# A change to a kernel

A Trainium2 kernel in raw Bass. Each change is traced through the code before it is run; then its result is given, and at the end why.

## The inputs

From the reference program:

~~~python
kernel_name = 'mk_sandwich_d4_jaxref_r8_c25b3a'
~~~

The reference program's inputs, by name, type and shape:

~~~text
L0_attn_x: float32 [1, 2048, 128]
L0_attn_ln1_w: float32 [128]
L0_attn_ln1_b: float32 [128]
L0_attn_ln2_w: float32 [128]
L0_attn_ln2_b: float32 [128]
L0_attn_time_decay: float32 [128]
L0_attn_time_first: float32 [128]
L0_attn_tmk: float32 [128]
L0_attn_tmv: float32 [128]
L0_attn_tmr: float32 [128]
L0_attn_att_kw: float32 [128, 128]
L0_attn_att_vw: float32 [128, 128]
L0_attn_att_rw: float32 [128, 128]
L0_attn_att_ow: float32 [128, 128]
L0_attn_f_tmk: float32 [128]
L0_attn_f_tmr: float32 [128]
L0_attn_f_kw: float32 [512, 128]
L0_attn_f_rw: float32 [128, 128]
L0_attn_f_vw: float32 [128, 512]
L0_ffn_Win: float32 [128, 64]
L0_ffn_bin_: float32 [64]
L0_ffn_W1: float32 [64, 16]
L0_ffn_b1: float32 [64, 16]
L0_ffn_W2: float32 [64, 16]
L0_ffn_b2: float32 [64]
L0_ffn_Wout: float32 [64, 128]
L0_ffn_bout: float32 [128]
L1_attn_wq: float32 [128, 128]
L1_attn_wk: float32 [128, 128]
L1_attn_wv: float32 [128, 128]
L1_attn_wo: float32 [128, 128]
L1_attn_wg1: float32 [128, 8]
L1_attn_wg2: float32 [8, 128]
L1_attn_norm_w: float32 [128]
L1_ffn_k0: bool [256, 512]
L1_ffn_k1: bool [512, 512]
L1_ffn_k2: bool [512, 128]
L1_ffn_s0: float32 []
L1_ffn_s1: float32 []
L1_ffn_s2: float32 []
L2_attn_in_proj_weight: float32 [3072, 128]
L2_attn_in_proj_bias: float32 [3072]
L2_attn_out_proj_weight: float32 [128, 1024]
L2_attn_out_proj_bias: float32 [128]
L2_ffn_router_w: float32 [64, 128]
L2_ffn_e_bias: float32 [64]
L2_ffn_Wg: float32 [64, 128, 64]
L2_ffn_Wu: float32 [64, 128, 64]
L2_ffn_Wd: float32 [64, 64, 128]
L2_ffn_SWg: float32 [128, 128]
L2_ffn_SWu: float32 [128, 128]
L2_ffn_SWd: float32 [128, 128]
L3_attn_in_proj_w: float32 [512, 128]
L3_attn_conv_w: float32 [256, 1, 4]
L3_attn_conv_b: float32 [256]
L3_attn_x_proj_w: float32 [32, 256]
L3_attn_dt_proj_w: float32 [256, 256]
L3_attn_dt_proj_b: float32 [256]
L3_attn_A_log: float32 [256, 16]
L3_attn_D_param: float32 [256]
L3_attn_out_proj_w: float32 [128, 256]
L3_ffn_gate_w: float32 [16, 128]
L3_ffn_gate_bias: float32 [16]
L3_ffn_w1: float32 [16, 64, 128]
L3_ffn_w2: float32 [16, 128, 64]
L3_ffn_w3: float32 [16, 64, 128]
L3_ffn_ws1: float32 [64, 128]
L3_ffn_ws2: float32 [128, 64]
L3_ffn_ws3: float32 [64, 128]
~~~

## The kernel

This version passes the check below. Parts that the changes do not touch are left out, as marked.

~~~python
from contextlib import ExitStack, contextmanager
import concourse.bass as bass
import numpy as np
from concourse import mybir
P = 128
T = 2048
N = 512
CHUNKS = T // N
TILES = N // P
PAD = 4
LEAD = 3
F32 = mybir.dt.float32
F32R = mybir.dt.float32r
BF16 = mybir.dt.bfloat16
U8 = mybir.dt.uint8
ALU = mybir.AluOpType
ACT = mybir.ActivationFunctionType
AX_X = mybir.AxisListType.X
LAYERS = 8
NORMS = ["pre0", "ln1", "ln2", "post0", "pre1", "post1", "pre2", "rms", "post2", "pre3", "post3",
         "pre4", "post4", "pre5", "post5", "pre6", "post6", "pre7", "post7"]
NORM = {name: i for i, name in enumerate(NORMS)}
ACT_SQUARES = [n for n in NORMS if n.startswith("post") or n in ("ln2", "rms")]
POOL_SQUARES = [n for n in NORMS if n not in ACT_SQUARES]
CENTRED = (2, 4, 6)
BIG = 1e30
B_BANKS = (2, 3, 6, 7)
LAYOUT = [
    [("kw", 128), ("vw", 128), ("rw", 128), ("ow", 128), ("frw", 128), ("fkw", 512), ("fvw", 512),
     ("vec", 12)],
    [("win", 128), ("wout", 128), ("w1", 8), ("b1", 8), ("w2", 8), ("bin", 1), ("b2", 1), ("bout", 1)],
    [("wq", 128), ("wk", 128), ("wv", 1024), ("wg1", 8), ("wg2", 128), ("wo", 128), ("norm_w", 1),
     ("head_sum", 1024), ("head_mean", 128)],
    [("s", 3)],
    [("wv", 1024), ("wo", 1024), ("bv", 8), ("bo", 1)],
    [("router", 64), ("bias", 64), ("before", 64)],
# ... lines 37 to 40 left out
AT = []
# ... lines 42 to 47 left out
WIDTH = [sum(w for _, w in cols) for cols in LAYOUT]
PAIR = 3 * 128
DERIVED = 1024
ARENA = [4 * 1024, 4 * 1024]
def cols(c, off=0, n=N):
    return bass.ds(c * N + off, n) if not isinstance(c, int) else slice(c * N + off, c * N + off + n)
class Chain:
    def __init__(self, eng, sem):
        self.eng, self.sem, self.n, self.reg = eng, sem, 0, 0
    def __call__(self, ins):
        ins.then_inc(self.sem, 1)
        self.n += 1
    def wait(self, but=0):
        self.eng.wait_ge(self.sem, self.reg + (self.n - but))
    @contextmanager
    def each(self, count, per):
        start, reg = self.n, self.reg
        with self.eng.Fori(0, count) as i:
            self.reg = reg + i * per
            yield i
        assert self.n - start == per, (self.n - start, per)
        self.reg = reg
        self.n = start + count * per
def y_before(layer):
    return CHUNKS * (1 + sum(k not in CENTRED for k in range(layer)))
def hold(eng, sem, value):
    if not isinstance(value, int) or value > 0:
        eng.wait_ge(sem, value)
        if not isinstance(value, int):
            eng.nop(nofuse=True)
def at_least(eng, sem, value):
    if not isinstance(value, int) or value > 0:
        eng.wait_ge(sem, value)
def sandwich(nc, x, out, weights, bools, moe0, moe1, consts, selectors, rope):
    ctx = ExitStack()
    with ctx:
        def sb(name, shape, dt=F32):
            return ctx.enter_context(nc.sbuf_tensor(name, shape, dt))
        names = """w_loaded bools_loaded sel_loaded consts_loaded x_loaded rope_loaded pair_loaded0 pair_loaded1
# ... lines 87 to 91 left out
            nam_s_bank nam_relu nam_used nam_hi nam_lo_dve nam_lo_pool nam_setup nam_bias_bank nam_bias
            q_bank2 k_bank2 g1_bank g2_bank k2_ready sigq_ready q_used g1_ready gate_ready
            m_ready md_ready me_ready s_ready rs_ready vb_bank vb_used st_ready
            qm_ready qm_used og_ready nrm_ready wo_bank setup2
            f_setup a1_bank a1_relu a2_bank a2_relu a3_bank
            comb_bank comb_ready
            lg_bank lg_ready sc_bank parts_ready ct_bank ct_ready
            g_bank u_bank c_bank sg_ready t_ready hid_ready e_done
            a_ready xs_bank xs_ready conv_ready xa_ready z_bank z_ready dt_bank dt_ready dl_ready du_ready bc_bank bc_read bcp_ready
            bb_bank cb_bank bs_ready da_ready db_ready hs_done hc_ready sum_done
            x_hi_ready x_split gu_hi_ready gu_split d_hi_ready d_split hh_ready hl_ready
            sc_copied qr_ready fx_split a1_split a2_split
            yt_ready yg_ready mo_bank mo_ready sum_ready back_ready""".split()
        s = {n: ctx.enter_context(nc.semaphore(n)) for n in names}
        resid = sb("resid", [P, T])
        mean0 = sb("mean0", [P, T])
        normed = sb("normed", [P, T])
        y = sb("y", [P, T])
        sq = sb("sq", [P, T])
        rstd = sb("rstd", [P, T])
        tmp = sb("tmp", [P, T])
        with nc.sbuf_tensor("g", [P, 13, T + PAD], F32) as g:
# ... lines 114 to 122 left out
        carry = sb("carry", [P, 32])
        ps = ctx.enter_context(nc.psum_tensor("ps", [P, 8, N], F32))
        ident, centring, averaging = (const[:, i * 128:(i + 1) * 128] for i in range(3))
        sel_bc, sel_coef = sel[:, 0:32, :], sel[:, 32:48, :]
        def W(layer, name, a=0, b=None):
            lo, hi = AT[layer][name]
            return arena[layer % 2][:, lo + a:(hi if b is None else lo + b)]
        def derived(layer, a, b):
            return arena[layer % 2][:, WIDTH[layer] + a:WIDTH[layer] + b]
        def G(i, c, off=0, n=N):
            return g[:, i, cols(c, off, n)]
        def turned(a, n_experts):
            per_bank = N // n_experts
            at = (a % per_bank) * n_experts
            return ps[:, 4 + a // per_bank, at:at + n_experts]
        def nam_hidden(j):
            return g[:, j // 4, (j % 4) * N:(j % 4 + 1) * N]
        def nam_parts(j):
            return [parts[:, k + j // 4, (j % 4) * N:(j % 4 + 1) * N] for k in (2, 4)]
        def nam_lo_of(j):
            return "nam_lo_dve" if j % 2 == 0 else "nam_lo_pool"
        def two_of(a, b, k):
            return g[:, a if k % 4 < 2 else b, 2 * (k % 2) * N:2 * (k % 2 + 1) * N].rearrange("p (r n) -> p r n", r=2)
        def H(c):
            return normed[:, cols(c)]
# ... lines 148 to 164 left out
        coef_rows = g[0:96, 4, 0:T].bitcast(BF16).rearrange("p (t n) -> p t n", t=2)
        bc_rows = g[0:96, 12, 0:1536].bitcast(BF16)
        pair_w = [g[:, 7, i * PAIR:(i + 1) * PAIR] for i in range(2)]
        x_hi, x_lo, hid_hi, hid_lo = (parts[:, k, 0:T] for k in (8, 9, 10, 11))
        w_hi = [parts[:, 12, 2 * i * PAIR:(2 * i + 1) * PAIR] for i in range(2)]
        w_lo = [parts[:, 12, (2 * i + 1) * PAIR:2 * (i + 1) * PAIR] for i in range(2)]
        x_tiles = x.rearrange("(c a p) f -> p c a f", a=TILES, p=P)
        out_tiles = out.rearrange("(c a p) f -> p c a f", a=TILES, p=P)
        x_in = g[:, 11:13, 0:1024]
        block = ctx.enter_context(nc.Block())
        @block.sync
        def _(sp):
            for c in range(CHUNKS):
                sp.dma_start(x_in[:, c // 2, (c % 2) * 512:(c % 2 + 1) * 512]
                             .rearrange("p (a f) -> p a f", a=TILES), x_tiles[:, c]).then_inc(s["x_loaded"], 16)
                if c == 0:
                    sp.dma_start(const[:, :], consts[:, :]).then_inc(s["consts_loaded"], 16)
            lo = 0
            for layer in range(LAYERS):
                if layer >= 2:
                    sp.wait_ge(s["centred"], CHUNKS * (layer + 1))
                sp.dma_start(arena[layer % 2][:, 0:WIDTH[layer]],
                             weights[:, lo:lo + WIDTH[layer]]).then_inc(s["w_loaded"], 16)
                sp.wait_ge(s["w_loaded"], 16 * (layer + 1))
                lo += WIDTH[layer]
                if layer == 3:
                    sp.dma_start(kbool_words, bools[:, :]).then_inc(s["bools_loaded"], 16)
                if layer == 4:
                    sp.dma_start(sel[:, :, :], selectors[:, :, :]).then_inc(s["sel_loaded"], 16)
                if layer == 2:
                    sp.dma_start(g[:, 10:12, 0:T], rope[:, :, :]).then_inc(s["rope_loaded"], 16)
                for moe_layer, dram, pairs, first in ((5, moe0, 32, 0), (7, moe1, 8, 33)):
                    if layer != moe_layer:
                        continue
                    if moe_layer == 7:
                        sp.wait_ge(s["yg_ready"], CHUNKS)
                    sp.dma_start(pair_w[1], dram[0, :, :]).then_inc(s["pair_loaded1"], 16)
                    sp.dma_start(pair_w[0], dram[1, :, :]).then_inc(s["pair_loaded0"], 16)
                    with sp.Fori(0, pairs // 2 - 1) as i:
                        for k in (0, 1):
                            sp.wait_ge(s["d_split"], 2 * i + (first + 1 + k))
                            sp.dma_start(pair_w[1 - k], dram[bass.ds(2 * i + 2 + k, 1), :, :]
                                         .rearrange("a p n -> p (a n)"))\
                              .then_inc(s["pair_loaded1" if k == 0 else "pair_loaded0"], 16)
                    sp.wait_ge(s["d_split"], first + pairs - 1)
                    sp.dma_start(pair_w[1], dram[pairs, :, :]).then_inc(s["pair_loaded1"], 16)
            for c in range(CHUNKS):
                sp.wait_ge(s["back_ready"], c + 1)
                sp.dma_start(out_tiles[:, c], g[:, 10, cols(c)].rearrange("p (a f) -> p a f", a=TILES))\
                  .then_inc(s["out_stored"], 16)
            sp.wait_ge(s["out_stored"], 16 * CHUNKS)
        @block.tensor
        def _(pe):
            def mm(o, lhsT, rhs, start=True, stop=True, **kw):
                return nc.tensor.matmul(o, lhsT, rhs, start=start, stop=stop, **kw)
            def centre(base, src, bank, ready="y_ready"):
                for c in range(CHUNKS):
                    pe.wait_ge(s[ready], base + c + 1)
                    mm(ps[:, bank + c, :], centring, src(c)).then_inc(s["centred"], 1)
            def variance(name, bank=4, matrix=averaging):
                by = "sq_act" if name in ACT_SQUARES else "sq_pool"
                k = (ACT_SQUARES if name in ACT_SQUARES else POOL_SQUARES).index(name)
                for c in range(CHUNKS):
                    pe.wait_ge(s[by], k * CHUNKS + c + 1)
                    mm(ps[:, bank + c, :], matrix, sq[:, cols(c)]).then_inc(s["var_ready"], 1)
            def boundary(layer):
                if layer not in CENTRED:
                    centre(y_before(layer), lambda c: y[:, cols(c)], 0)
                if layer == 3:
                    pe.wait_ge(s["comb_ready"], 2)
                variance(f"post{layer}")
                if layer + 1 < LAYERS:
                    variance(f"pre{layer + 1}")
            def h(layer, c):
                pe.wait_ge(s["h_ready"], layer * CHUNKS + c + 1)
            def three_passes(o, w, x, start=True, stop=True):
                mm(o, w[0], x[0], start, False, skip_group_check=True)
                mm(o, w[0], x[1], False, False, skip_group_check=True)
                return mm(o, w[1], x[0], False, stop, skip_group_check=True)
# ... lines 244 to 311 left out
            def spread_v(e, c):
                pe.wait_ge(s["vb_used"], 8 * c + e + 1)
                mm(ps[:, e % 4, :], W(2, "wv", e * 128, e * 128 + 128), H(c)).then_inc(s["vb_bank"], 1)
            def features(c, more):
                for e in range(8):
                    if e < 5 or more:
                        spread_v((e + 3) % 8, c + (e + 3) // 8)
                    pe.wait_ge(s["qm_ready"], 8 * c + e + 5)
                    for r in range(2):
                        last = mm(ps[:, 4 + c, :] if isinstance(c, int) else
                                  ps[:, bass.ds(c + 4, 1), :].rearrange("p a n -> p (a n)"),
                                  W(2, "head_sum", e * 128, e * 128 + 128),
                                  g[:, 2, (2 * (e % 2) + r) * N:(2 * (e % 2) + r + 1) * N],
                                  e == 0 and r == 0, e == 7 and r == 1)
                    last.then_inc(s["qm_used"], 1)
# ... lines 327 to 341 left out
            def in_parts(o, w, x, start=True, stop=True):
                mm(o, w, x[0], start, False)
                return mm(o, w, x[1], False, stop)
            def first(c):
                pe.wait_ge(s["fx_split"], c + 1)
                pe.wait_ge(s["a1_relu"], 4 * c)
                for m in range(4):
                    in_parts(ps[:, m, :], sign0[:, m * 128:m * 128 + 128],
                             (x_hi[:, cols(c)], x_lo[:, cols(c)])).then_inc(s["a1_bank"], 1)
            def tile_of(parts_of, k):
                return [p[:, k * N:(k + 1) * N] for p in parts_of]
# ... lines 353 to 390 left out
            def experts(layer, n_experts, pairs, order, r0):
# ... lines 392 to 403 left out
                pe.wait_ge(s["x_split"], CHUNKS * (order + 1))
                def product(o, slot, at, hi, lo, start=True, stop=True):
                    hi_w, lo_w = w_hi[slot][:, at:at + 128], w_lo[slot][:, at:at + 128]
                    mm(o, hi_w, hi, start, False, skip_group_check=True)
                    mm(o, hi_w, lo, False, False, skip_group_check=True)
                    return mm(o, lo_w, hi, False, stop, skip_group_check=True)
                def turn(n, slot, c, coef=None, down=None):
# ... lines 411 to 417 left out
                    if coef is not None:
                        t, q = coef
                        pe.wait_ge(s["hid_ready"], n)
                        mm(ps[:, 6, :], sel_coef[:, q, :].rearrange("p a n -> p (a n)"),
                           coef_rows[:, t, cols(c)]).then_inc(s["c_bank"], 1)
                def down_product(n, c, slot, start=False, stop=False):
                    if c == 0:
                        pe.wait_ge(s["d_split"], n // 4 + 1 if isinstance(n, int) else down_round[0])
                    pe.wait_ge(s["hl_ready"], n + 1)
                    product(ps[:, c, :], slot, 256, hid_hi[:, cols(c)], hid_lo[:, cols(c)], start, stop)\
                        .then_inc(s["e_done"], 1)
                down_round = [None]
                def round_of(r, slot, coef, before, stop=False):
                    pe.wait_ge(s["gu_split"], r + 1)
                    down_round[0] = r + 1
                    for c in range(CHUNKS):
                        down = (slot, before is None, stop) if c == 3 else before
                        turn(4 * r + c, slot, c, coef, down)
# ... lines 436 to 477 left out
                                  k == 0, k == 1)
                    last.then_inc(s["dt_bank"], 1)
            pe.wait_ge(s["dt_ready"], 2 * CHUNKS)
            for k in range(2):
                last = mm(ps[:, 0, k * 128:k * 128 + 128], W(6, "wout", k * 128, k * 128 + 128), centring)
            last.then_inc(s["mo_bank"], 1)
            pe.wait_ge(s["bcp_ready"], CHUNKS)
            def row(n):
                return sel_bc[:, bass.ds(n, 1), :].rearrange("p a n -> p (a n)")
            def spread_b(k, n, c, step):
                at_least(pe, s["bs_ready"], step - 3)
                mm(ps[:, B_BANKS[k], :], row(n), bc_rows[:, cols(c)]).then_inc(s["bb_bank"], 1)
            def spread_c(nb, n, c, step):
                at_least(pe, s["hc_ready"], step - 1)
                mm(ps[:, 4 + nb, :], row(n + 16), bc_rows[:, cols(c)]).then_inc(s["cb_bank"], 1)
            def sum_n(nb, step, stop=False):
                pe.wait_ge(s["hc_ready"], step + 1)
                for i in range(2):
                    last = mm(ps[:, i, :], ident, tmp[:, (2 * nb + i) * N:(2 * nb + i + 1) * N], False, stop,
                              skip_group_check=True)
                last.then_inc(s["sum_done"], 1)
            for k in range(4):
                spread_b(k, k, 0, k)
            spread_c(0, 0, 0, 0)
            pe.sem_inc(s["sum_done"], 2)
            with pe.Fori(0, CHUNKS) as c:
                def spread_ahead(k, n):
                    spread_b(k, n + 4, c, 16 * c + n + 4)
                    spread_c((k + 1) % 2, n + 1, c, 16 * c + n + 1)
                spread_ahead(0, 0)
                pe.wait_ge(s["mo_ready"], 1)
                pe.wait_ge(s["yt_ready"], 2 * c + 1)
                for i in range(2):
                    mm(ps[:, i, :], diag_d[:, i, :], G(i, c), True, False, skip_group_check=True)
                sum_n(0, 16 * c)
                for k in range(1, 4):
                    spread_ahead(k, k)
                    sum_n(k % 2, 16 * c + k)
                with pe.Fori(1, 3) as m:
                    for k in range(4):
                        spread_ahead(k, 4 * m + k)
                        sum_n(k % 2, 16 * c + 4 * m + k)
                for k in range(4):
                    spread_b(k, k, c + 1, 16 * c + 16 + k)
                    spread_c((k + 1) % 2, 13 + k if k < 3 else 0, c + k // 3, 16 * c + 13 + k)
                    sum_n(k % 2, 16 * c + 12 + k, True)
            pe.wait_ge(s["yt_ready"], 2 * CHUNKS + 1)
            for c in range(CHUNKS):
                pe.wait_ge(s["yg_ready"], c + 1)
                for k in range(2):
                    last = mm(ps[:, c, :], wout_centred[:, k * 128:k * 128 + 128], G(2 + k, c), k == 0, k == 1)
                last.then_inc(s["centred"], 1)
            boundary(6)
            experts(7, 16, 8, 1, 33)
            boundary(7)
            for c in range(CHUNKS):
# ... lines 534 to 539 left out
        def _(act):
            chain = Chain(act, s["act_chain"])
            def f(o, i, func, **kw):
                return nc.scalar.activation(o, i, func, **kw)
            def use_log_exp():
                act.preload_act_table_set("natural_log_exp_and_others")
            def square(name, src, sem, base, **bias):
                k = ACT_SQUARES.index(name)
                for c in range(CHUNKS):
                    act.wait_ge(s[sem], base + c + 1)
                    f(sq[:, cols(c)], src(c), ACT.Square, **bias).then_inc(s["sq_act"], 1)
            def rstd_of(name, eps, bank=4):
                k = NORM[name]
                for c in range(CHUNKS):
                    act.wait_ge(s["var_ready"], k * CHUNKS + c + 1)
                    chain(f(rstd[:, cols(c)], ps[:, bank + c, :], ACT.Ln, bias=eps))
                    chain.wait()
                    f(rstd[:, cols(c)], rstd[:, cols(c)], ACT.Exp, scale=-0.5).then_inc(s["rstd_ready"], 1)
            def boundary(layer):
                square(f"post{layer}", lambda c: ps[:, c, :], "centred", CHUNKS * (layer + 2),
                       **(dict(bias=comb_bias) if layer == 4 else {}))
                rstd_of(f"post{layer}", eps5)
                if layer + 1 < LAYERS:
                    rstd_of(f"pre{layer + 1}", eps5)
            use_log_exp()
            act.wait_ge(s["zeroed"], 1)
            for c in range(CHUNKS):
                act.wait_ge(s["raw_ready"], c + 1)
                f(y[:, cols(c)], ps[:, c, :], ACT.Copy).then_inc(s["y_ready"], 1)
            rstd_of("pre0", eps5, 0)
            rstd_of("ln1", eps5, 0)
            act.wait_ge(s["w_loaded"], 16)
            f(small[:, 15:16], W(0, "vec", 10, 11), ACT.Exp).then_inc(s["decay_ready"], 1)
            for c in range(CHUNKS):
                act.wait_ge(s["k_bank"], c + 1)
                f(G(5, c), ps[:, c, :], ACT.Copy)
                act.wait_ge(s["v_bank"], c + 1)
                f(G(6, c), ps[:, 4 + c, :], ACT.Copy).then_inc(s["kv_ready"], 1)
            for c in range(CHUNKS):
                act.wait_ge(s["r_bank"], c + 1)
                f(G(7, c), ps[:, c, :], ACT.Sigmoid).then_inc(s["sr_ready"], 1)
            use_log_exp()
            for c in range(CHUNKS):
                act.wait_ge(s["d12_ready"], c + 1)
                f(G(11, c), G(11, c), ACT.Exp, bias=small[:, 14:15])
                f(G(12, c), G(12, c), ACT.Exp).then_inc(s["eb_ready"], 1)
                act.wait_ge(s["d34_ready"], c + 1)
                f(G(1, c), G(1, c), ACT.Exp)
                f(G(2, c), G(2, c), ACT.Exp, bias=W(0, "vec", 7, 8)).then_inc(s["ee_ready"], 1)
            for c in range(CHUNKS):
                act.wait_ge(s["den_ready"], c + 1)
                chain(f(y[:, cols(c)], y[:, cols(c)], ACT.Ln))
                chain.wait()
                f(y[:, cols(c)], y[:, cols(c)], ACT.Exp, scale=-1.0).then_inc(s["rd_ready"], 1)
            square("ln2", lambda c: ps[:, 4 + c, :], "centred", CHUNKS)
            rstd_of("ln2", eps5, 0)
# ... lines 596 to 607 left out
            def nam_out(c):
                act.wait_ge(s["nam_used"], 8 * c + 8)
                act.wait_ge(s["nam_bias"], 1)
                f(y[:, cols(c)], ps[:, 4 + c, :], ACT.Identity, bias=nam_bout).then_inc(s["y_ready"], 1)
# ... lines 612 to 622 left out
            for c in range(CHUNKS):
                act.wait_ge(s["k_bank2"], c + 1)
                f(G(0, c), ps[:, c, :], ACT.Copy).then_inc(s["k2_ready"], 1)
                act.wait_ge(s["q_bank2"], c + 1)
                f(G(5, c), ps[:, 4 + c, :], ACT.Sigmoid).then_inc(s["sigq_ready"], 1)
            for c in range(CHUNKS):
                act.wait_ge(s["g1_bank"], c + 1)
                f(tmp[0:8, cols(c)], ps[0:8, c, :], ACT.Copy).then_inc(s["g1_ready"], 1)
            for c in range(CHUNKS):
                act.wait_ge(s["g2_bank"], c + 1)
# ... lines 633 to 647 left out
            def first(c):
                act.wait_ge(s["a1_split"], 4 * c)
                for m in range(4):
                    act.wait_ge(s["a1_bank"], 4 * c + m + 1)
                    f(g[:, 0, m * N:(m + 1) * N], ps[:, m, :], ACT.Relu, scale=scales[:, 0:1])\
                        .then_inc(s["a1_relu"], 1)
            first(0)
            for c in range(CHUNKS):
# ... lines 656 to 666 left out
                act.wait_ge(s["a3_bank"], c + 1)
                f(y[:, cols(c)], ps[:, 7, :], ACT.Copy, scale=scales[:, 2:3]).then_inc(s["y_ready"], 1)
            act.wait_ge(s["comb_bank"], 2)
            f(comb, ps[:, 6, 0:128], ACT.Copy)
            f(comb_bias, ps[:, 5, 0:1], ACT.Copy).then_inc(s["comb_ready"], 1)
            boundary(3)
            boundary(4)
            def experts(layer, n_experts, pairs, order, r0):
                base1, base0 = (0, 0) if layer == 5 else (17, 16)
                for c in range(CHUNKS):
                    act.wait_ge(s["h_ready"], CHUNKS * layer + c + 1)
                    f(x_hi[:, cols(c)], H(c), ACT.Copy).then_inc(s["x_hi_ready"], 1)
                    act.wait_ge(s["lg_bank"], CHUNKS * order + c + 1)
                    f(sc_rows[0:n_experts, cols(c)], ps[0:n_experts, c, :], ACT.Sigmoid).then_inc(s["lg_ready"], 1)
                def gate_up_hi(r, slot, loaded):
                    act.wait_ge(s[f"pair_loaded{slot}"], loaded)
                    at_least(act, s["u_bank"], 4 * r - 4)
                    f(w_hi[slot][:, 0:256], pair_w[slot][:, 0:256], ACT.Copy).then_inc(s["gu_hi_ready"], 1)
                def down_hi(r, slot):
                    at_least(act, s["e_done"], 4 * r - 4)
                    f(w_hi[slot][:, 256:384], pair_w[slot][:, 256:384], ACT.Copy).then_inc(s["d_hi_ready"], 1)
                def silu(n, par):
                    act.wait_ge(s["g_bank"], n + 1)
                    at_least(act, s["t_ready"], n - 1)
                    f(g[:, 5, par * N:(par + 1) * N], ps[:, 4 if par == 0 else 7, :], ACT.Silu)\
                        .then_inc(s["sg_ready"], 1)
                def hidden_hi(n, c):
                    act.wait_ge(s["hid_ready"], n + 1)
                    at_least(act, s["e_done"], n - 3)
                    f(hid_hi[:, cols(c)], g[:, 6, (c % 2) * N:(c % 2 + 1) * N], ACT.Copy).then_inc(s["hh_ready"], 1)
                def round_of(r, slot, following=None):
                    for c in range(CHUNKS):
                        silu(4 * r + c, c % 2)
                        if c or not isinstance(r, int) or r > r0:
                            hidden_hi(4 * r + (c - 1), (c - 1) % 4)
                        if following is not None and c == 0:
                            gate_up_hi(r + 1, 1 - slot, following)
                        if following is not None and c == 3:
                            down_hi(r + 1, 1 - slot)
# ... lines 706 to 712 left out
                for c in range(CHUNKS):
                    act.wait_ge(s["ct_bank"], CHUNKS * order + c + 1)
                    f(coef_rows[:, :, cols(c)], ps[0:96, 4 + c, :].bitcast(BF16).rearrange("p (t n) -> p t n", t=2),
                      ACT.Copy).then_inc(s["ct_ready"], 1)
                round_of(r0 + 1, 0, 16 * (base1 + 2))
                with act.Fori(0, pairs // 2 - 1) as i:
# ... lines 719 to 723 left out
                for c in range(CHUNKS):
                    act.wait_ge(s["e_done"], CHUNKS * (r0 + pairs) + c + 1)
                    f(y[:, cols(c)], ps[:, c, :], ACT.Copy).then_inc(s["y_ready"], 1)
            experts(5, 64, 32, 0, 0)
            boundary(5)
            act.wait_ge(s["w_loaded"], 7 * 16)
            act.wait_ge(s["a_ready"], 1)
            f(neg_a, W(6, "a_log"), ACT.Exp).then_inc(s["a_ready"], 1)
            for c in range(CHUNKS):
                for i in range(2):
                    act.wait_ge(s["xs_bank"], 2 * c + i + 1)
                    f(g[:, 8 + i, cols(c, LEAD)], ps[:, 4 * i + c, :], ACT.Copy).then_inc(s["xs_ready"], 1)
            for c in range(CHUNKS):
                for i in range(2):
# ... lines 738 to 747 left out
                    chain(f(G(8 + i, c), ps[:, 4 * i + c, :], ACT.Abs, bias=W(6, "dt_b", i, i + 1)))
                    chain.wait()
                    chain(f(G(8 + i, c), G(8 + i, c), ACT.Exp, scale=-1.0))
                    chain.wait()
                    f(G(8 + i, c), G(8 + i, c), ACT.Ln, bias=one).then_inc(s["dt_ready"], 1)
            act.wait_ge(s["mo_bank"], 1)
            f(wout_centred, ps[:, 0, 0:256], ACT.Copy).then_inc(s["mo_ready"], 1)
            act.wait_ge(s["dl_ready"], CHUNKS)
            act.wait_ge(s["a_ready"], 3)
            def state_step(c, k, n):
                nb = k % 2
                step = 16 * c + n
                act.wait_ge(s["bb_bank"], step + 1)
                act.wait_ge(s["db_ready"], step + 1)
                f(g[:, 8, k * N:(k + 1) * N], ps[:, B_BANKS[k], :], ACT.Copy).then_inc(s["bs_ready"], 1)
                hold(act, s["hs_done"], step + 1)
                for i in range(2):
                    f(g[:, 9, (2 * nb + i) * N:(2 * nb + i + 1) * N], G(4 + i, c), ACT.Exp,
                      scale=neg_a[:, bass.ds(n + 16 * i, 1)]).then_inc(s["da_ready"], 1)
            def states_2_to_15(c):
                for n in (2, 3):
                    state_step(c, n, n)
                with act.Fori(1, 4) as m:
                    for k in range(4):
                        state_step(c, k, 4 * m + k)
            def sums_out(c):
                hold(act, s["sum_done"], 16 * c + 18)
                for i in range(2):
                    f(G(i, c), ps[:, i, :], ACT.Copy).then_inc(s["yt_ready"], 1)
            act.sem_inc(s["yt_ready"], 1)
            for n in (0, 1):
                state_step(0, n, n)
            with act.Fori(0, CHUNKS - 1) as c:
                states_2_to_15(c)
                for n in (0, 1):
                    state_step(c + 1, n, n)
                sums_out(c)
            states_2_to_15(CHUNKS - 1)
            sums_out(CHUNKS - 1)
            boundary(6)
            experts(7, 16, 8, 1, 33)
            boundary(7)
            for c in range(CHUNKS):
                act.wait_ge(s["raw_ready"], CHUNKS + c + 1)
                f(G(10, c), ps[:, 4 + c, :], ACT.Copy).then_inc(s["back_ready"], 1)
        @block.gpsimd
        def _(pool):
            pv = nc.gpsimd
            def square(name, src, sem, base):
                for c in range(CHUNKS):
                    pool.wait_ge(s[sem], base + c + 1)
                    pv.tensor_tensor(sq[:, cols(c)], src(c), src(c), ALU.mult).then_inc(s["sq_pool"], 1)
            def R(c):
                return resid[:, cols(c)]
            square("pre0", R, "x_ready", 0)
            square("ln1", H, "h_ready", 0)
            def token_shift(base):
                for c in range(CHUNKS):
                    pool.wait_ge(s["h1_ready"], base + c + 1)
                    pv.tensor_tensor(G(1, c), G(0, c, 1), G(0, c, 0), ALU.subtract).then_inc(s["d_ready"], 1)
# ... lines 808 to 816 left out
            def experts(layer, pairs, order, r0):
# ... lines 818 to 821 left out
                def weights_lo(r, slot, a, b, ready, done):
                    pool.wait_ge(s[ready], r + 1)
                    pv.tensor_tensor(w_lo[slot][:, a:b], pair_w[slot][:, a:b], w_hi[slot][:, a:b].bitcast(F32),
                                     ALU.subtract).then_inc(s[done], 1)
                def gate_up_lo(r, slot):
                    weights_lo(r, slot, 0, 256, "gu_hi_ready", "gu_split")
                def down_lo(r, slot):
                    weights_lo(r, slot, 256, 384, "d_hi_ready", "d_split")
                def round_of(r, slot, following=True):
                    for c in range(CHUNKS):
                        if following and c == 1:
                            gate_up_lo(r + 1, 1 - slot)
                        pool.wait_ge(s["hh_ready"], 4 * r + (c + 1))
                        pv.tensor_tensor(hid_lo[:, cols(c)], g[:, 6, (c % 2) * N:(c % 2 + 1) * N],
                                         hid_hi[:, cols(c)].bitcast(F32), ALU.subtract).then_inc(s["hl_ready"], 1)
                    if following:
                        down_lo(r + 1, 1 - slot)
# ... lines 839 to 846 left out
            for layer in range(1, LAYERS):
# ... lines 848 to 879 left out
                if layer == 6:
                    pool.wait_ge(s["du_ready"], CHUNKS)
                    pool.sem_inc(s["db_ready"], 4)
                    with pool.Fori(0, CHUNKS) as c:
                        with pool.Fori(0, 4) as m:
                            for k in range(4):
                                nb = k % 2
                                step = 16 * c + 4 * m + k
                                pool.wait_ge(s["bs_ready"], step + 1)
                                hold(pool, s["hs_done"], step + 1)
                                pv.tensor_tensor(
                                    g[:, 10, 2 * nb * N:(2 * nb + 2) * N].rearrange("p (i n) -> p i n", i=2),
                                    g[:, 6:8, cols(c)],
                                    g[:, 8:9, k * N:(k + 1) * N].to_broadcast([P, 2, N]),
                                    ALU.mult).then_inc(s["db_ready"], 1)
        @block.vector
        def _(dve):
            v = nc.vector
            chain = Chain(dve, s["dve_chain"])
            def tt(o, a, b, op=ALU.mult):
                return v.tensor_tensor(o, a, b, op)
            def scale_by_rstd(name, o, src, done):
                for c in range(CHUNKS):
                    dve.wait_ge(s["rstd_ready"], NORM[name] * CHUNKS + c + 1)
                    tt(o(c), src(c), rstd[:, cols(c)]).then_inc(s[done], 1)
            def R(c):
                return resid[:, cols(c)]
            def boundary(layer):
                for c in range(CHUNKS):
                    dve.wait_ge(s["rstd_ready"], NORM[f"post{layer}"] * CHUNKS + c + 1)
                    if layer == 4:
                        chain(v.scalar_tensor_tensor(tmp[:, cols(c)], ps[:, c, :], comb_bias, rstd[:, cols(c)],
                                                     ALU.add, ALU.mult))
                    else:
                        chain(tt(tmp[:, cols(c)], ps[:, c, :], rstd[:, cols(c)]))
                    chain.wait()
                    tt(R(c), R(c), tmp[:, cols(c)], ALU.add).then_inc(s["x_ready"], 1)
                if layer + 1 < LAYERS:
                    scale_by_rstd(f"pre{layer + 1}", H, R, "h_ready")
# ... lines 919 to 943 left out
            def mix(o, amount, c):
                return v.scalar_tensor_tensor(o, G(1, c), amount, G(0, c, 0), ALU.mult, ALU.add)
# ... lines 946 to 1059 left out
            def inputs(e, c):
                hold(dve, s["vb_bank"], 8 * c + e + 1)
                tt(two_of(0, 11, e), g[:, 6:8, cols(c)],
                   ps[:, e % 4:e % 4 + 1, :].to_broadcast([P, 2, N])).then_inc(s["vb_used"], 1)
            def carry_on(e, c):
                dve.wait_ge(s["st_ready"], 8 * c + e + 1)
                chain(v.tensor_copy(carry[:, 2 * e:2 * e + 2], two_of(1, 10, e)[:, :, N - 1]))
# ... lines 1067 to 1094 left out
            def split(o, src):
                chain(v.tensor_copy(o[0], src))
                chain.wait()
                return tt(o[1], src, o[0].bitcast(F32), ALU.subtract)
            def split_input(c):
                dve.wait_ge(s["h_ready"], 3 * CHUNKS + c + 1)
                split((x_hi[:, cols(c)], x_lo[:, cols(c)]), H(c)).then_inc(s["fx_split"], 1)
            def split_hidden(o, c, buffer, used, relu, done):
                dve.wait_ge(s[used[0]], used[1])
                for k in range(4):
                    dve.wait_ge(s[relu], 4 * c + k + 1)
                    at = slice(k * N, (k + 1) * N)
                    split((o[0][:, at], o[1][:, at]), g[:, buffer, at]).then_inc(s[done], 1)
# ... lines 1108 to 1135 left out
                def by(ap, k):
                    return ap.rearrange("p (a e) -> p a e", e=k)
                def over(ap, n):
                    return by(ap, 1).to_broadcast([P, ap.shape[1], n])
                def square_of(ap, axis):
                    q = by(ap, groups)
                    q = q.unsqueeze(3) if axis == 2 else q.unsqueeze(2)
                    return q.to_broadcast([P, tiles, groups, groups])
                def step(ins):
                    chain(ins)
                    chain.wait()
# ... lines 1147 to 1256 left out
            for c in range(CHUNKS):
                dve.wait_ge(s["xs_ready"], 2 * c + 2)
                for j in range(4):
                    for i in range(2):
                        window, tap = g[:, 8 + i, cols(c, j)], W(6, "conv", 4 * i + j, 4 * i + j + 1)
                        if j == 0:
                            chain(v.tensor_scalar(G(4 + i, c), window, tap, None, ALU.mult))
                            continue
                        chain.wait(but=0 if (j, i) == (3, 1) else 1)
                        last = v.scalar_tensor_tensor(G(4 + i, c), window, tap, G(4 + i, c), ALU.mult, ALU.add)
                        if j < 3:
                            chain(last)
                        else:
                            last.then_inc(s["conv_ready"], 1)
            v.memset(g[0:96, 12, T // 2:T // 2 + N // 2], 0.0)
            chain(v.memset(carry[:, :], 0.0))
            rest = tmp[0:96, 0:N]
            mid = tmp[0:96, N:2 * N].bitcast(BF16)[:, 0:N]
            def b_and_c(c):
                high = bc_rows[0:96, cols(c)]
                dve.wait_ge(s["bc_bank"], c + 1)
                chain(v.tensor_copy(high, ps[0:96, c, :]))
                chain.wait()
                v.tensor_tensor(rest, ps[0:96, c, :], high, ALU.subtract).then_inc(s["bc_read"], 1)
                dve.wait_ge(s["bc_read"], c + 1)
                chain(v.tensor_copy(mid, rest))
                chain.wait()
                chain(v.tensor_copy(high[32:64], mid[32:64]))
                v.tensor_tensor(high[64:96], rest[64:96], mid[64:96], ALU.subtract).then_inc(s["bcp_ready"], 1)
# ... lines 1286 to 1288 left out
                    b_and_c(c + 1)
                dve.wait_ge(s["dt_ready"], 2 * c + 2)
                tt(g[:, 4:6, cols(c)], g[:, 8:10, cols(c)], g[:, 10:12, cols(c)], ALU.add)\
                    .then_inc(s["dl_ready"], 1)
                dve.wait_ge(s["dl_ready"], c + 1)
                tt(g[:, 6:8, cols(c)], g[:, 4:6, cols(c)], g[:, 0:2, cols(c)]).then_inc(s["du_ready"], 1)
            chain.wait()
            dve.wait_ge(s["bcp_ready"], CHUNKS)
            dve.sem_inc(s["hs_done"], 2)
            carried = carry.rearrange("p (i n) -> p i n", i=2)
            def buffer_of(k):
                home = g[:, 11, :] if k < 2 else y
                return home[:, 2 * (k % 2) * N:2 * (k % 2 + 1) * N].rearrange("p (i n) -> p i n", i=2)
            def scan(k, n, step):
                dve.wait_ge(s["da_ready"], 2 * step + 2)
                dve.wait_ge(s["db_ready"], step + 5)
                chain.wait(but=1)
                dve.nop(nofuse=True)
                for i in range(2):
                    at = slice((2 * (k % 2) + i) * N, (2 * (k % 2) + i + 1) * N)
                    ins = v.tensor_tensor_scan(buffer_of(k)[:, i, :], g[:, 9, at], g[:, 10, at],
                                               carry[:, bass.ds(n + 16 * i, 1)], ALU.mult, ALU.add)
                ins.then_inc(s["hs_done"], 1)
            def times_c(k, n, step):
                nb = k % 2
                dve.wait_ge(s["cb_bank"], step + 1)
                dve.wait_ge(s["sum_done"], step + 1)
                hold(dve, s["hs_done"], step + 3)
                tt(tmp[:, 2 * nb * N:(2 * nb + 2) * N].rearrange("p (i n) -> p i n", i=2), buffer_of(k),
                   ps[:, 4 + nb:5 + nb, :].to_broadcast([P, 2, N])).then_inc(s["hc_ready"], 1)
                chain(v.tensor_copy(carried[:, :, bass.ds(n, 1)], buffer_of(k)[:, :, N - 1:N]))
            with chain.each(CHUNKS, 16) as c:
                scan(0, 0, 16 * c)
                with chain.each(3, 4) as m:
                    for k in range(4):
                        n = 4 * m + k
                        scan((k + 1) % 4, n + 1, 16 * c + n + 1)
                        times_c(k, n, 16 * c + n)
                for n in range(12, 15):
                    scan((n + 1) % 4, n + 1, 16 * c + n + 1)
                    times_c(n % 4, n, 16 * c + n)
                times_c(3, 15, 16 * c + 15)
            chain.wait()
            for c in range(CHUNKS):
                dve.wait_ge(s["yt_ready"], 2 * c + 3)
                tt(g[:, 2:4, cols(c)], g[:, 0:2, cols(c)], g[:, 2:4, cols(c)]).then_inc(s["yg_ready"], 1)
            boundary(6)
            experts(7, 16, 8, 4, 2, 4, 1, 33)
            boundary(7)
            for c in range(CHUNKS):
                dve.wait_ge(s["x_ready"], LAYERS * CHUNKS + c + 1)
                tt(G(9, c), R(c), mean0[:, cols(c)], ALU.add).then_inc(s["sum_ready"], 1)
def kernel(**inputs):
# ... lines 1342 to 1347 left out
    def L(layer, name):
        return a[f"L{layer // 2}_{'attn' if layer % 2 == 0 else 'ffn'}_{name}"]
    def tiled(m):
        return m.reshape(-1, P, m.shape[1]).transpose(1, 0, 2).reshape(P, -1)
    def col(v):
        return v.reshape(-1, P).T
    def rows(m):
        return _np.concatenate([m, _np.zeros((P - m.shape[0], m.shape[1]), m.dtype)], 0)
    def all_rows(v):
        return _np.broadcast_to(v.reshape(1, -1), (P, v.size))
    def twice(m):
        return _np.concatenate([m, m], 0)
    def halves(m):
        return m.reshape(64, 8, 2).transpose(2, 0, 1).reshape(P, 8)
# ... lines 1362 to 1365 left out
    def before(n):
        i = _np.arange(n)
        m = _np.zeros(64)
        m[:n * n] = (i[None] < i[:, None]).reshape(-1)
        return all_rows(m.astype(f32))
# ... lines 1371 to 1403 left out
    def pairs(gate, up, down):
        E, Hn, I = gate.shape
        w = [m.reshape(E // 2, 2, Hn, I).transpose(0, 2, 1, 3).reshape(E // 2, Hn, 2 * I) for m in (gate, up)]
        return _np.concatenate(w + [down.reshape(E // 2, 2 * I, Hn)], 2)
    def wide(m):
        return _np.concatenate([m, _np.zeros((P, P - m.shape[1]), m.dtype)], 1)
    shared5 = _np.concatenate([L(5, "SWg"), L(5, "SWu"), L(5, "SWd")], 1)[None]
    shared7 = _np.concatenate([wide(L(7, "ws1").T), wide(L(7, "ws3").T), rows(L(7, "ws2").T)], 1)[None]
    T_ = (0, 2, 1)
# ... lines 1413 to 1432 left out
    for name, m in host.items():
        m = _np.ascontiguousarray(m)
        arrays[f"in_{name}_dram"] = m
        aps[name] = nc.dram_tensor(f"in_{name}_dram", m.shape, _mybir.dt.from_np(m.dtype),
                                   kind="ExternalInput").ap()
    out = nc.dram_tensor("out_dram", (T, P), _mybir.dt.float32, kind="ExternalOutput").ap()
# ... lines 1439 to 1443 left out
~~~

## The check

Each version is built for the chip and then run in the instruction-level simulator with its race detector on. The run must end, and the outputs must be finite and agree with the reference within bounds. A version can fail by a data race, a semaphore race, a deadlock, NaN or inf, wrong values, a read of memory that it has not written, or a refusal by the build. The simulator fills memory that was never written with NaN and refuses most reads of bytes that still belong to an earlier tile.

## Change 1, to the kernel above

~~~diff
--- before.py
+++ after.py
@@ -24,7 +24,8 @@
 POOL_SQUARES = [n for n in NORMS if n not in ACT_SQUARES]
 CENTRED = (2, 4, 6)
 BIG = 1e30
-B_BANKS = (2, 3, 6, 7)
+B_BANK, C_BANK = 4, 5
+DA_BANKS = (2, 6)
 LAYOUT = [
     [("kw", 128), ("vw", 128), ("rw", 128), ("ow", 128), ("frw", 128), ("fkw", 512), ("fvw", 512),
      ("vec", 12)],
@@ -98,7 +99,7 @@
             lg_bank lg_ready sc_bank parts_ready ct_bank ct_ready
             g_bank u_bank c_bank sg_ready t_ready hid_ready e_done
             a_ready xs_bank xs_ready conv_ready xa_ready z_bank z_ready dt_bank dt_ready dl_ready du_ready bc_bank bc_read bcp_ready
-            bb_bank cb_bank bs_ready da_ready db_ready hs_done hc_ready sum_done
+            bb_bank cb_bank bs_ready da_ready db_ready hs_done hc_ready sum_done carry_saved
             x_hi_ready x_split gu_hi_ready gu_split d_hi_ready d_split hh_ready hl_ready
             sc_copied qr_ready fx_split a1_split a2_split
             yt_ready yg_ready mo_bank mo_ready sum_ready back_ready""".split()
@@ -171,6 +172,12 @@
         x_tiles = x.rearrange("(c a p) f -> p c a f", a=TILES, p=P)
         out_tiles = out.rearrange("(c a p) f -> p c a f", a=TILES, p=P)
         x_in = g[:, 11:13, 0:1024]
+        carried = carry.rearrange("p (i n) -> p i n", i=2)
+        def states(k):
+            home = g[:, 11, :] if k < 2 else y
+            return home[:, 2 * (k % 2) * N:2 * (k % 2 + 1) * N].rearrange("p (i n) -> p i n", i=2)
+        def decays(nb, i):
+            return ps[:, DA_BANKS[nb] + i, :]
         block = ctx.enter_context(nc.Block())
         @block.sync
         def _(sp):
@@ -484,42 +491,42 @@
             pe.wait_ge(s["bcp_ready"], CHUNKS)
             def row(n):
                 return sel_bc[:, bass.ds(n, 1), :].rearrange("p a n -> p (a n)")
-            def spread_b(k, n, c, step):
-                at_least(pe, s["bs_ready"], step - 3)
-                mm(ps[:, B_BANKS[k], :], row(n), bc_rows[:, cols(c)]).then_inc(s["bb_bank"], 1)
-            def spread_c(nb, n, c, step):
-                at_least(pe, s["hc_ready"], step - 1)
-                mm(ps[:, 4 + nb, :], row(n + 16), bc_rows[:, cols(c)]).then_inc(s["cb_bank"], 1)
+            def spread_b(n, c, step):
+                at_least(pe, s["bs_ready"], step)
+                mm(ps[:, B_BANK, :], row(n), bc_rows[:, cols(c)]).then_inc(s["bb_bank"], 1)
+            def spread_c(n, c, step):
+                at_least(pe, s["hc_ready"], step)
+                mm(ps[:, C_BANK, :], row(n + 16), bc_rows[:, cols(c)]).then_inc(s["cb_bank"], 1)
             def sum_n(nb, step, stop=False):
                 pe.wait_ge(s["hc_ready"], step + 1)
                 for i in range(2):
                     last = mm(ps[:, i, :], ident, tmp[:, (2 * nb + i) * N:(2 * nb + i + 1) * N], False, stop,
                               skip_group_check=True)
                 last.then_inc(s["sum_done"], 1)
-            for k in range(4):
-                spread_b(k, k, 0, k)
-            spread_c(0, 0, 0, 0)
+            for n in range(3):
+                spread_b(n, 0, n)
+            spread_c(0, 0, 0)
             pe.sem_inc(s["sum_done"], 2)
             with pe.Fori(0, CHUNKS) as c:
-                def spread_ahead(k, n):
-                    spread_b(k, n + 4, c, 16 * c + n + 4)
-                    spread_c((k + 1) % 2, n + 1, c, 16 * c + n + 1)
-                spread_ahead(0, 0)
+                def spread_ahead(n):
+                    spread_b(n + 3, c, 16 * c + n + 3)
+                    spread_c(n + 1, c, 16 * c + n + 1)
+                spread_ahead(0)
                 pe.wait_ge(s["mo_ready"], 1)
                 pe.wait_ge(s["yt_ready"], 2 * c + 1)
                 for i in range(2):
                     mm(ps[:, i, :], diag_d[:, i, :], G(i, c), True, False, skip_group_check=True)
                 sum_n(0, 16 * c)
                 for k in range(1, 4):
-                    spread_ahead(k, k)
+                    spread_ahead(k)
                     sum_n(k % 2, 16 * c + k)
                 with pe.Fori(1, 3) as m:
                     for k in range(4):
-                        spread_ahead(k, 4 * m + k)
+                        spread_ahead(4 * m + k)
                         sum_n(k % 2, 16 * c + 4 * m + k)
                 for k in range(4):
-                    spread_b(k, k, c + 1, 16 * c + 16 + k)
-                    spread_c((k + 1) % 2, 13 + k if k < 3 else 0, c + k // 3, 16 * c + 13 + k)
+                    spread_b((15 + k) % 16, c + (k > 0), 16 * c + 15 + k)
+                    spread_c((13 + k) % 16, c + k // 3, 16 * c + 13 + k)
                     sum_n(k % 2, 16 * c + 12 + k, True)
             pe.wait_ge(s["yt_ready"], 2 * CHUNKS + 1)
             for c in range(CHUNKS):
@@ -754,22 +761,25 @@
             f(wout_centred, ps[:, 0, 0:256], ACT.Copy).then_inc(s["mo_ready"], 1)
             act.wait_ge(s["dl_ready"], CHUNKS)
             act.wait_ge(s["a_ready"], 3)
-            def state_step(c, k, n):
+            def state_step(c, k, n, saved=None):
                 nb = k % 2
                 step = 16 * c + n
                 act.wait_ge(s["bb_bank"], step + 1)
                 act.wait_ge(s["db_ready"], step + 1)
-                f(g[:, 8, k * N:(k + 1) * N], ps[:, B_BANKS[k], :], ACT.Copy).then_inc(s["bs_ready"], 1)
+                f(g[:, 8, k * N:(k + 1) * N], ps[:, B_BANK, :], ACT.Copy).then_inc(s["bs_ready"], 1)
                 hold(act, s["hs_done"], step + 1)
                 for i in range(2):
-                    f(g[:, 9, (2 * nb + i) * N:(2 * nb + i + 1) * N], G(4 + i, c), ACT.Exp,
+                    f(decays(nb, i), G(4 + i, c), ACT.Exp,
                       scale=neg_a[:, bass.ds(n + 16 * i, 1)]).then_inc(s["da_ready"], 1)
+                if saved is not None:
+                    f(carried[:, :, bass.ds(saved, 1)], states((k + 2) % 4)[:, :, N - 1:N], ACT.Copy)\
+                        .then_inc(s["carry_saved"], 1)
             def states_2_to_15(c):
                 for n in (2, 3):
-                    state_step(c, n, n)
+                    state_step(c, n, n, n - 2)
                 with act.Fori(1, 4) as m:
                     for k in range(4):
-                        state_step(c, k, 4 * m + k)
+                        state_step(c, k, 4 * m + k, 4 * m + k - 2)
             def sums_out(c):
                 hold(act, s["sum_done"], 16 * c + 18)
                 for i in range(2):
@@ -780,7 +790,7 @@
             with act.Fori(0, CHUNKS - 1) as c:
                 states_2_to_15(c)
                 for n in (0, 1):
-                    state_step(c + 1, n, n)
+                    state_step(c + 1, n, n, 14 + n)
                 sums_out(c)
             states_2_to_15(CHUNKS - 1)
             sums_out(CHUNKS - 1)
@@ -1295,40 +1305,34 @@
             chain.wait()
             dve.wait_ge(s["bcp_ready"], CHUNKS)
             dve.sem_inc(s["hs_done"], 2)
-            carried = carry.rearrange("p (i n) -> p i n", i=2)
-            def buffer_of(k):
-                home = g[:, 11, :] if k < 2 else y
-                return home[:, 2 * (k % 2) * N:2 * (k % 2 + 1) * N].rearrange("p (i n) -> p i n", i=2)
+            dve.sem_inc(s["carry_saved"], 4)
             def scan(k, n, step):
                 dve.wait_ge(s["da_ready"], 2 * step + 2)
                 dve.wait_ge(s["db_ready"], step + 5)
-                chain.wait(but=1)
-                dve.nop(nofuse=True)
+                hold(dve, s["carry_saved"], step + 1)
                 for i in range(2):
                     at = slice((2 * (k % 2) + i) * N, (2 * (k % 2) + i + 1) * N)
-                    ins = v.tensor_tensor_scan(buffer_of(k)[:, i, :], g[:, 9, at], g[:, 10, at],
+                    ins = v.tensor_tensor_scan(states(k)[:, i, :], decays(k % 2, i), g[:, 10, at],
                                                carry[:, bass.ds(n + 16 * i, 1)], ALU.mult, ALU.add)
                 ins.then_inc(s["hs_done"], 1)
-            def times_c(k, n, step):
+            def times_c(k, step):
                 nb = k % 2
                 dve.wait_ge(s["cb_bank"], step + 1)
                 dve.wait_ge(s["sum_done"], step + 1)
                 hold(dve, s["hs_done"], step + 3)
-                tt(tmp[:, 2 * nb * N:(2 * nb + 2) * N].rearrange("p (i n) -> p i n", i=2), buffer_of(k),
-                   ps[:, 4 + nb:5 + nb, :].to_broadcast([P, 2, N])).then_inc(s["hc_ready"], 1)
-                chain(v.tensor_copy(carried[:, :, bass.ds(n, 1)], buffer_of(k)[:, :, N - 1:N]))
-            with chain.each(CHUNKS, 16) as c:
+                tt(tmp[:, 2 * nb * N:(2 * nb + 2) * N].rearrange("p (i n) -> p i n", i=2), states(k),
+                   ps[:, C_BANK:C_BANK + 1, :].to_broadcast([P, 2, N])).then_inc(s["hc_ready"], 1)
+            with dve.Fori(0, CHUNKS) as c:
                 scan(0, 0, 16 * c)
-                with chain.each(3, 4) as m:
+                with dve.Fori(0, 3) as m:
                     for k in range(4):
                         n = 4 * m + k
                         scan((k + 1) % 4, n + 1, 16 * c + n + 1)
-                        times_c(k, n, 16 * c + n)
+                        times_c(k, 16 * c + n)
                 for n in range(12, 15):
                     scan((n + 1) % 4, n + 1, 16 * c + n + 1)
-                    times_c(n % 4, n, 16 * c + n)
-                times_c(3, 15, 16 * c + 15)
-            chain.wait()
+                    times_c(n % 4, 16 * c + n)
+                times_c(3, 16 * c + 15)
             for c in range(CHUNKS):
                 dve.wait_ge(s["yt_ready"], 2 * c + 3)
                 tt(g[:, 2:4, cols(c)], g[:, 0:2, cols(c)], g[:, 2:4, cols(c)]).then_inc(s["yg_ready"], 1)
~~~

### Trace

1. Hunks in diff order.
   - Constants: `B_BANKS` goes. `B_BANK, C_BANK = 4, 5` and `DA_BANKS = (2, 6)` arrive.
   - Semaphore `carry_saved` is added.
   - Shared helpers: `carried`, `states(k)` (g plane 11 or y), and `decays(nb, i)` (banks 2,3 for nb=0 and 6,7 for nb=1).
   - PE: `spread_b` uses bank 4 and waits `bs_ready >= step`. `spread_c` uses bank 5 and waits `hc_ready >= step`. The B lead drops from 4 to 3, and the tail indices change.
   - ACT: the exps go to PSUM `decays`. A new copy writes a `carried` column and increments `carry_saved`. The callers pass `saved`.
   - DVE: `carry_saved` is preloaded with 4. `scan` reads PSUM and waits on `carry_saved` in place of the chain. `times_c` drops its copy, and the chain loops become plain `Fori`.

2. Bank map in the loop: 0,1 hold the sums, 2,3 and 6,7 the decays, 4 is B, 5 is C. All eight are distinct. The sums accumulate with start False while `spread_b` and `spread_c` use the default start True. The Trainium skill's PSUM page limits that clear to the bank written, so banks 0 and 1 keep their bits.

3. Operand legality. The ACT exps write fp32 to PSUM, a 4-byte dtype. `tensor_tensor_scan` takes `decays(k % 2, i)` from PSUM, `g[:, 10, at]` from SBUF and carry from SBUF, so one tensor input is in PSUM. `times_c` also has one. The carry copy is a [P,2,1] fp32 SBUF-to-SBUF copy. All are legal.

4. Are banks 2 to 7 free at entry? PE passes `dt_ready >= 2 * CHUNKS` and `bcp_ready >= CHUNKS` before the first `spread_b`. ACT's first decay write comes after `bb_bank >= 1`, hence after the DVE reads of `ps[0:96, c, :]` in banks 0 to 3. Banks 6 and 7 were read by ACT before its `dt_ready` increments, which PE waited for before that `spread_b`. Closed.

5. Decay banks. ACT at step s holds `hs_done >= s + 1`. With the preload of 2, that means scans 0..s-2 are done, so parity s%2 is free. The scan waits `da_ready >= 2s + 2`, which is both exps. At s=5: hs_done 6 means scans 0..3, while scan 4 may be reading the other pair of banks. No collision.

6. Bank 4 in mid run: `spread_b` at step 7 waits `bs_ready >= 7`, copies 0..6 done; ACT's copy 7 waits `bb_bank >= 8`. Bank 5: `spread_c` at step 7 waits `hc_ready >= 7`, times 0..6 done; times 7 waits `cb_bank >= 8`. Neither bank ever has two engines at once.

7. Carry. At step s ACT saves column s-2 from `states((k + 2) % 4)`, after `hs_done >= s + 1`, so scan s-2 has finished both reading the old column and writing the state. For `state_step(c + 1, n, n, 14 + n)`, states index n+2 equals (14+n)%4. Scan s waits `carry_saved >= s + 1`: with the preload of 4, steps 0..s-4 are saved. That frees the states slot and includes column s-16. The largest wait is 64 and the supply is 4 + 62 = 66. `hold` adds the nop before the scalar read.

8. Removing `chain.wait(but=1)`: may scan s overwrite `states(k)` while times s-4 still reads it? `times_c` at s-2, earlier on DVE, waits `cb_bank >= s - 1`. The matching `spread_c` waited `hc_ready >= s - 2`, so times 0..s-3 are complete. Ordered. The tmp halves are still covered by `sum_done >= step + 1`.

9. `carry_saved` has two sources: DVE's `sem_inc` of 4 and ACT. ACT's first increment, at step 2, needs `hs_done >= 3`, so scan 0 is done, and that scan was issued after the `sem_inc`. Waits 1 to 4 are met by the preload. The increments are ordered.

10. Start of PE. `spread_b` for steps 0,1,2 waits bs_ready 0,1,2. ACT copies step 0 (`bb_bank` 1, db preload 4), its hold on hs_done 1 is met by the preload, then it copies step 1. `spread_b(2)` goes. `spread_c(0)` has no wait. In the loop `spread_ahead(0)` asks bs_ready 3 (ACT step 2) and hc_ready 1 (times 0: needs scan 1, whose decays need only hs_done 2). Progress holds.

11. Middle trip, c=0, n=8: `spread_b` step 11 waits bs_ready 11, ACT's copy 10. ACT gets there after its step 9 holds `hs_done >= 10`, scans 0..7 done. `spread_c(9)` waits hc_ready 9, times 8, which needs sum 6 and `cb_bank` 9. All were issued earlier on PE. No cycle.

12. Chunk boundary, c=0, tail k=0..3: `spread_b` steps 15,16,17,18 wait bs_ready 15,16,17,18. ACT's `state_step(c + 1, n, n, 14 + n)` supplies copies 16 and 17 (bs_ready 17 and 18) before `sums_out(0)`. Those need hs_done 17 and 18 at most, scans to 15, and nothing beyond `spread_c(15)`, which k=2 issues. The k=3 wait of 18 needs copy 17, after ACT step 16's hold on hs_done 17, scans to 14. It passes.

13. Last trip, c=3: the same tail gives `spread_b((15 + k) % 16, c + (k > 0), 16 * c + 15 + k)` at steps 63,64,65,66, with waits `bs_ready >= 63, 64, 65, 66`. How many copies does ACT make? Two before the loop, 3 x (14 + 2) = 48 inside it, and 14 in the final `states_2_to_15(CHUNKS - 1)`: 64 in all. Is there a preload on `bs_ready`? Pool reads copy `step` after `bs_ready >= step + 1`, so the count carries no offset, and the diff adds no `sem_inc` for it. The ACT code after the final `sums_out` is `boundary(6)`.

14. Against the passing code: its tail steps were 64..67 with `at_least(pe, s["bs_ready"], step - 3)`, waits of 61..64, all within 64. Now k=1 (64) passes once copy 63 lands, but k=2 asks for 65, which nothing supplies.

15. Consequence. PE stops before `spread_c(15, 3, 63)`. `cb_bank` stays at 63, so `times_c(3, 63)` waiting for 64 never runs. ACT's `sums_out(3)` holds `sum_done >= 66`, but only sums 0..61 have run: 2 + 62 = 64. PE, DVE and ACT all stand still. Reads at `cols(c + 1)` past chunk 3: k=1 at c=3 reads `bc_rows` columns 2048..2559 of a view 3072 wide. This is in bounds, and the `memset` at g plane 12, words 1024 to 1280, covers exactly those bf16 columns, so nothing fails there first.

16. Weighing: every handoff through step 61 closes, and no race, illegal operand or uninitialised read was found. The surplus B spreads in the last chunk wait for 65 against a supply of 64. That is independent of schedule, so a hang at the end of the layer 6 scan is the forecast.

Verdict before the run: it deadlocks (chance of passing: 3 in 100).

### Result

The version deadlocked.

~~~text
DeadlockException: Deadlock detected!
simulate(): machine quiescent with 41 timeline(s) still parked — deadlock:
  core 0 I-114: parked on SemWait { wait: SyncWait { sync_type: semaphore, id: 237, ant_name: Some("yg_ready"), wait_mode: sem_ge_imm, wait_value: Some(4), wait_reg: None }, receive_overhead_ns: 0 }
  core 0 I-1762: parked on SemWait { wait: SyncWait { sync_type: semaphore, id: 216, ant_name: Some("bs_ready"), wait_mode: sem_ge_reg, wait_value: None, wait_reg: Some("PE_tmp_1759") }, receive_overhead_ns: 29 }
  core 0 I-3635: parked on SemWait { wait: SyncWait { sync_type: semaphore, id: 221, ant_name: Some("sum_done"), wait_mode: sem_ge_imm, wait_value: Some(66), wait_reg: None }, receive_overhead_ns: 8 }
[cut]
~~~

## Trying a fix

Steps 13 to 15 found it: the cut message parks `bs_ready` at a PE register (value unprinted), `sum_done` at 66 and `yg_ready` at 4. ACT must supply the two missing counts before its last `sums_out`, ordered after copy 63; the surplus spreads then need no reader.

~~~diff
--- before.py
+++ after.py
@@ -794,4 +794,6 @@
                 sums_out(c)
             states_2_to_15(CHUNKS - 1)
+            act.wait_ge(s["bs_ready"], 16 * CHUNKS)
+            act.sem_inc(s["bs_ready"], 2)
             sums_out(CHUNKS - 1)
             boundary(6)
~~~

The count reaches 66, so PE passes its waits for 65 and 66, issues `spread_c` for step 63 and finishes the sums. The added wait for 64 puts the increment after all 64 copies, so it cannot stand in for a copy at PE's or Pool's wait for 64. The surplus spreads write bank 4 after its last read. What remains is a fault in the decay or carry handoffs, or in left-out lines, that the hang hid. Chance of passing: 88 in 100.

The patched version passed the check.

The run confirms that the count of 66 ends the deadlock; the patched version was not run on a chip. The patch cures the fault: after copy 63 no `state_step` copy reads bank 4, so the two added counts license no early write. It gives up no overlap, since `sums_out(3)` already waits for sums that need every copy. "ACT must supply" is too strong: PE could skip the three surplus B spreads, which the patch keeps.

## Why change 1 failed

The rule is in the code: a wait above the total number of increments never ends. The kernel before the change also spread past the end, and its `step - 3` kept those waits within the supply. A chip would hang too, since the Trainium skill's page on debugging hangs names unsatisfiable semaphore waits as a cause (not run).

The trace in hindsight. The forecast of a deadlock was right, and steps 13 and 14 decided it; step 15's chain also recounts from the printed lines.

The handoffs of steps 5 to 9 ran through all 64 steps of the patched version in the simulator, which settles nothing about the chip.

To carry over. When a change alters the count that a wait asks for, or how far a loop looks ahead, recount the waits of the last trip against the total number of increments that their semaphore receives.
